# A change to a kernel

A Trainium2 kernel in raw Bass. Each change is traced through the code before it is run; then its result is given, and at the end why.

## The inputs

From the reference program:

~~~python
kernel_name = 'mk_conv_seq_d2_conv_nhwc512_r2_66afb5'
~~~

The reference program's inputs, by name, type and shape:

~~~text
x: float32 [2, 32, 32, 256]
L0_conv_gamma: float32 [256]
L0_conv_beta: float32 [256]
L0_conv_wq: float32 [256, 256]
L0_conv_bq: float32 [256]
L0_conv_wk: float32 [256, 256]
L0_conv_bk: float32 [256]
L0_conv_wv: float32 [256, 256]
L0_conv_bv: float32 [256]
L0_conv_wp: float32 [256, 256]
L0_conv_bp: float32 [256]
L1_conv_gn_gamma: float32 [256]
L1_conv_gn_beta: float32 [256]
L1_conv_wq: float32 [256, 256]
L1_conv_bq: float32 [256]
L1_conv_wk: float32 [256, 256]
L1_conv_bk: float32 [256]
L1_conv_wv: float32 [256, 256]
L1_conv_bv: float32 [256]
L1_conv_wo: float32 [256, 256]
L1_conv_bo: float32 [256]
~~~

## The kernel

This version passes the check below. Parts that the changes do not touch are left out, as marked.

~~~python
from contextlib import ExitStack
import concourse.bass as bass
from concourse import mybir
F32 = mybir.dt.float32
F32R = mybir.dt.float32r
ALU = mybir.AluOpType
ACT = mybir.ActivationFunctionType
AX_X = mybir.AxisListType.X
P = 128
GROUPS = 32
EPS = (1e-5, 1e-6)
BANK = 512
VECTORS = ("gamma", "beta", "bv", "bq", "bk", "bp")
WIDE = VECTORS[3:]
def two_attention_layers(nc, x, layers, vectors, out):
    IMAGES, N, C = x.shape
    LAYERS = len(layers)
    UNITS = IMAGES * LAYERS
    KC = C // P
    NB = N // P
    HALVES = N // BANK
    CHUNKS = UNITS * HALVES
    QB = BANK // P
    PER_GROUP = C // GROUPS
    WX = C + 2
    VX = 2 * C + 2
    SCALE = C ** -0.5
    NV = len(VECTORS)
    NR = NB // 2
    TQ = KC * HALVES
    RING = 4
    TILES = 12
# ... lines 33 to 35 left out
    out_rows = out.rearrange("b (p k) c -> b p k c", k=NB)
    def tile_of(c, kb):
        return (c * NB + kb) % TILES
    ring_order = []
    for u in range(UNITS):
        ring_order += [("t", u, 0, k) for k in range(KC)]
        ring_order += [("V", u, m) for m in range(NB)]
        ring_order += [("S", 2 * u, kb) for kb in range(NB)]
        ring_order += [("t", u, 1, k) for k in range(KC)]
        ring_order += [("S", 2 * u + 1, kb) for kb in range(NB)]
    ring_place = {tile: n for n, tile in enumerate(ring_order)}
    with ExitStack() as ctx:
        def sb(name, shape, dt=F32, stack=ctx):
            return stack.enter_context(nc.sbuf_tensor(name, shape, dt))
        def ps(name):
            return ctx.enter_context(nc.psum_tensor(name, [P, BANK], F32))
        def sem(name):
            return ctx.enter_context(nc.semaphore(name))
# ... lines 54 to 71 left out
        V = [sb(f"V{i}", [P, NB, VX], F32R) for i in range(2)]
        w_row = sb("w_row", [P, NB])
        R = sb("R", [P, BANK])
# ... lines 75 to 77 left out
        M = sb("M", [P, BANK])
        S = sb("S", [P, TILES, BANK])
# ... lines 80 to 105 left out
        ring = [ps(f"ring{i}") for i in range(RING)]
        O = [ps(f"O{i}") for i in range(2)]
        X = ps("X")
        Z = ps("Z")
        def bank_of(*tile):
            return ring[ring_place[tile] % RING]
        ld_x = [[sem(f"ld_x{b}_{r}") for r in range(NR)] for b in range(IMAGES)]
        ld_w = {(l, k): sem(f"ld_{k}{l}") for l in range(LAYERS) for k in ("wq", "wk", "wv", "wp")}
        ld_vec = sem("ld_vec")
        ld_wide = [sem(f"ld_wide{l}") for l in range(LAYERS)]
# ... lines 116 to 142 left out
        ac_S = sem("ac_S")
# ... lines 144 to 156 left out
        dv_V = sem("dv_V")
# ... lines 158 to 161 left out
        dv_P = sem("dv_P")
        dv_inv = sem("dv_inv")
        dv_O = sem("dv_O")
        AGGR, DEV, DEV2, VARC, VARE, R0SQ, RERR, RSTD, GAIN, GMUL, SHIFT = range(1, 12)
        STAT = SHIFT
        def shifted_by_vector(c, kb):
            return c == CHUNKS - 1 and kb % 2 == 1
        every_tile = [(c, kb) for c in range(CHUNKS) for kb in range(NB)]
        def count_D(c, kb):
            mine = shifted_by_vector(c, kb)
            done = every_tile[:c * NB + kb + 1]
            return (dv_D if mine else po_D), sum(shifted_by_vector(*t) == mine for t in done)
        def count_R(c, kb):
            return c * (NB - 1) + kb
        block = ctx.enter_context(nc.Block())
        @block.sync
        def _(sp):
            def load_image(b):
                for r in range(NR):
                    sp.dma_start(xnat[:, b, 2 * r:2 * r + 2, :], x_rows[b, :, 2 * r:2 * r + 2, :]
                                 ).then_inc(ld_x[b][r], 16)
            def load_weights(l, names):
                for name in names:
                    sp.dma_start(w_raw[l, name][:], layers[l][name].rearrange("(k p) d -> p k d", p=P)
                                 ).then_inc(ld_w[l, name], 16)
            def load_wide(l):
                at = VECTORS.index(WIDE[0])
                sp.dma_start(wide[:, l], vectors_of_layer[:, l, at:at + len(WIDE), :].to_broadcast([P, len(WIDE), C])
                             ).then_inc(ld_wide[l], 16)
            load_weights(0, ("wq", "wk"))
            load_image(0)
            load_weights(0, ("wv", "wp"))
            load_weights(1, ("wq", "wk"))
            load_wide(0)
            load_weights(1, ("wv", "wp"))
            load_wide(1)
            load_image(1)
            for u in range(UNITS - IMAGES, UNITS):
                for i in range(NB):
                    sp.wait_ge(dv_O, u * NB + i + 1)
                    sp.dma_start(out_rows[u % IMAGES, :, i, :], xnat[:, u % IMAGES, i, :]).then_inc(stored, 16)
            sp.wait_ge(stored, 16 * IMAGES * NB)
        @block.gpsimd
        def _(pool):
            nc.gpsimd.memset(ident[:], 1.0).then_inc(po_const, 1)
            nc.gpsimd.memset(group_mean[:], 1.0 / PER_GROUP).then_inc(po_const, 1)
            pool.wait_ge(po_const, 2)
            nc.gpsimd.affine_select(out=ident[:], in_=ident[:], compare_op=ALU.is_equal, fill=0.0, base=0,
                                    pattern=[[-1, P]], channel_multiplier=1).then_inc(po_const, 1)
            gv = group_mean[:, :].rearrange("p (g j) -> p g j", j=PER_GROUP)
            nc.gpsimd.affine_select(out=gv, in_=gv, compare_op=ALU.is_ge, fill=0.0, base=0,
                                    pattern=[[-PER_GROUP, P // PER_GROUP], [0, PER_GROUP]],
                                    channel_multiplier=1).then_inc(po_const, 1)
            pool.wait_ge(po_const, 4)
            nc.gpsimd.affine_select(out=gv, in_=gv, compare_op=ALU.is_ge, fill=0.0, base=PER_GROUP - 1,
                                    pattern=[[PER_GROUP, P // PER_GROUP], [0, PER_GROUP]],
                                    channel_multiplier=-1).then_inc(po_const, 1)
            def power(v):
                pool.wait_ge(dv_stat, v * STAT + VARE)
                nc.gpsimd.tensor_tensor(r0[:], var_e[:], minus_half[:], ALU.pow).then_inc(po_r0, 1)
            def residual(u, i):
                pool.wait_ge(pe_xT, u * NR + i // 2 + 1)
                rows = xnat[:, u % IMAGES, i, :]
                nc.gpsimd.tensor_tensor(rows, rows, out_bias[:, u // IMAGES, :], ALU.add).then_inc(po_resid, 1)
            def shifted(c, kb):
                pool.wait_ge(ac_M, c + 1)
                tile = S[:, tile_of(c, kb), :]
                nc.gpsimd.tensor_tensor(tile, tile, M[:], ALU.add).then_inc(po_D, 1)
            pool.wait_ge(dv_const, 1)
            pool.wait_ge(dv_vec, 1)
            for l in range(LAYERS):
                nc.gpsimd.tensor_copy(wkT_bk[:, l, :, C], vec_cols[:, :, l * NV + VECTORS.index("bk")]
                                      ).then_inc(po_bk, 1)
            power(0)
            pool.wait_ge(dv_ob, 1)
            for u in range(UNITS):
                for i in range(NB):
                    residual(u, i)
                for kb in range(NB):
                    shifted(2 * u, kb)
                    if u < UNITS - 1 and kb == (4 if u == 0 else NB - 1):
                        power(u + 1)
                for kb in range(NB):
                    if not shifted_by_vector(2 * u + 1, kb):
                        shifted(2 * u + 1, kb)
        @block.scalar
        def _(act):
            act.dma_start(vec_rows[:], vectors).then_inc(ld_vec, 16)
            def raw_rows(v, r, bank):
                act.wait_ge(pe_xT, v * NR + r + 1)
                if v:
                    act.wait_ge(dv_xl, v * TQ)
                nc.scalar.copy(xraw[:, :, 2 * r * P:2 * (r + 1) * P], bank[:, :].rearrange("p (k n) -> p k n", k=KC)
                               ).then_inc(ac_xT, 1)
# ... lines 256 to 265 left out
            def Wx_high(l, k):
                bank = ring[2 + k][:, 0:C] if l == 0 else X[:, k * C:(k + 1) * C]
                act.wait_ge(pe_Wx, KC * l + (k + 1 if l == 0 else KC))
                nc.scalar.copy(Wx_hi[:, l, k, 0:C], bank).then_inc(ac_Wx, 1)
            def xn_high(v, q):
                h, k = divmod(q, KC)
                if v:
                    act.wait_ge(pe_S, v * 2 * NB)
                act.wait_ge(dv_xn, v * TQ + q + 1)
                cols = slice(h * BANK, (h + 1) * BANK)
                nc.scalar.copy(xn_hi[:, k, cols], xraw[:, k, cols]).then_inc(ac_xh, 1)
# ... lines 277 to 293 left out
            for k in range(KC):
                Wx_high(1, k)
            def t_high(u, h, k):
                act.wait_ge(pe_t, u * TQ + h * KC + k + 1)
                nc.scalar.activation(t_hi[:, k, h * BANK:(h + 1) * BANK], bank_of("t", u, h, k)[:], ACT.Identity,
                                     bias=att[:, u // IMAGES, U0 + k:U0 + k + 1]).then_inc(ac_t, 1)
            def v_high(u, m):
                if u >= 2:
                    act.wait_ge(pe_O, 2 * (u - 1) * QB)
                act.wait_ge(pe_V, u * NB + m + 1)
                nc.scalar.copy(V[u % 2][:, m, 0:C], bank_of("V", u, m)[:, 0:C]).then_inc(ac_V, 1)
            def score_copy(c, kb):
                if c * NB + kb >= TILES:
                    act.wait_ge(dv_P, c * NB + kb - TILES + 1)
                act.wait_ge(pe_S, c * NB + kb + 1)
                nc.scalar.copy(S[:, tile_of(c, kb), :], bank_of("S", c, kb)[:]).then_inc(ac_S, 1)
            def maxima(c):
                if c:
                    act.wait_ge(*count_D(c - 1, NB - 1))
                act.wait_ge(pe_M, c + 1)
                nc.scalar.copy(M[:], X[:]).then_inc(ac_M, 1)
            def exponentials(c, kb):
                if c * NB + kb >= TILES:
                    act.wait_ge(pe_O, ((c * NB + kb - TILES) // NB + 1) * QB)
                act.wait_ge(*count_D(c, kb))
                tile = tile_of(c, kb)
                nc.scalar.activation(P_hi[:, tile, :], S[:, tile, :], ACT.Exp)
                nc.scalar.activation(S[:, tile, :], S[:, tile, :], ACT.Exp).then_inc(ac_P, 1)
            for u in range(UNITS):
                before, first, second = 2 * u - 1, 2 * u, 2 * u + 1
                more = u < UNITS - 1
                for k in range(KC):
                    t_high(u, 0, k)
                if u:
                    exponentials(before, 3)
                for m in range(NB):
                    v_high(u, m)
                    if u and m == 3:
                        exponentials(before, 4)
                for kb in range(NB):
                    score_copy(first, kb)
                    if u and kb in (0, 2, 4):
                        exponentials(before, 5 + kb // 2)
                    if more and kb in (3, 6):
                        raw_rows(u + 1, kb // 3 - 1, Z)
                if u:
                    maxima(first)
                    exponentials(first, 0)
                    exponentials(first, 1)
                    if more:
                        raw_rows(u + 1, 2, Z)
                    exponentials(first, 2)
                for k in range(KC):
                    t_high(u, 1, k)
                if u:
                    exponentials(first, 3)
                elif more:
                    raw_rows(u + 1, 2, Z)
                for kb in range(NB):
                    score_copy(second, kb)
                    if kb == 0:
                        if more:
                            raw_rows(u + 1, 3, Z)
                        if not u:
                            maxima(first)
                    elif u and kb in (1, 2, 4, 5):
                        exponentials(first, {1: 4, 2: 5, 4: 6, 5: 7}[kb])
                    elif not u:
                        exponentials(first, kb - 1)
                if not u:
                    exponentials(first, NB - 1)
                if more:
                    for q in range(TQ):
                        xn_high(u + 1, q)
                maxima(second)
                for kb in range(3):
                    exponentials(second, kb)
            for kb in range(3, NB):
                exponentials(CHUNKS - 1, kb)
        @block.vector
        def _(dve):
# ... lines 375 to 382 left out
            dve.wait_ge(dv_const, 1)
            def statistics_of(v, r):
                dve.wait_ge(ac_xT, v * NR + r + 1)
                for k in range(KC):
                    last = nc.vector.bn_stats(bn[:, k, r, :], xraw[:, k, 2 * r * P:2 * (r + 1) * P])
                last.then_inc(dv_bn, 1)
# ... lines 389 to 396 left out
            def Wx_low(l, k):
                bank = ring[2 + k][:, 0:C] if l == 0 else X[:, k * C:(k + 1) * C]
                dve.wait_ge(ac_Wx, KC * l + (k + 1 if l == 0 else KC))
                nc.vector.tensor_tensor(Wx_lo[:, l, k, 0:C], bank, Wx_hi[:, l, k, 0:C].bitcast(F32), ALU.subtract
                                        ).then_inc(dv_Wx, 1)
# ... lines 402 to 407 left out
            def output_bias(l):
                dve.wait_ge(ld_wide[l], 16)
                dve.wait_ge(pe_ob, LAYERS)
                nc.vector.tensor_tensor(out_bias[:, l, :], Z[:, l * C:(l + 1) * C], wide[:, l, WIDE.index("bp"), :],
                                        ALU.add).then_inc(dv_ob, 1)
            def channel_statistics(v):
                dve.wait_ge(dv_bn, v * NR + NR)
                for k in range(KC):
                    last = nc.vector.bn_aggr(mv[:, k, :], bn[:, k, :, :].rearrange("p b s -> p (b s)"))
                last.then_inc(dv_stat, 1)
            def group_deviation(v):
                at = v * STAT
                dve.wait_ge(pe_gm, v + 1)
                nc.vector.tensor_copy(gmean[:], Z[:, 0:KC])
                dve.wait_ge(dv_stat, at + AGGR)
                nc.vector.tensor_tensor(dev[:], mv[:, :, 0], Z[:, 0:KC], ALU.subtract).then_inc(dv_stat, 1)
                dve.wait_ge(dv_stat, at + DEV)
                nc.vector.tensor_tensor(dev2[:], dev[:], dev[:], ALU.mult).then_inc(dv_stat, 1)
                dve.wait_ge(dv_stat, at + DEV2)
                nc.vector.tensor_tensor(var_c[:], dev2[:], mv[:, :, 1], ALU.add).then_inc(dv_stat, 1)
            def variance(v):
                dve.wait_ge(pe_gv, v + 1)
                nc.vector.tensor_scalar(var_e[:], Z[:, 0:KC], eps[:, v // IMAGES:v // IMAGES + 1], None, ALU.add
                                        ).then_inc(dv_stat, 1)
            def affine_map(v):
                at = v * STAT
                gamma, beta = (vec_cols[:, :, (v // IMAGES) * NV + n] for n in range(2))
                dve.wait_ge(po_r0, v + 1)
                nc.vector.tensor_tensor(r0sq[:], r0[:], r0[:], ALU.mult).then_inc(dv_stat, 1)
                dve.wait_ge(dv_stat, at + R0SQ)
                nc.vector.scalar_tensor_tensor(r_err[:], r0sq[:], -0.5, var_e[:], ALU.mult, ALU.mult
                                               ).then_inc(dv_stat, 1)
                dve.wait_ge(dv_stat, at + RERR)
                nc.vector.scalar_tensor_tensor(rstd[:], r_err[:], 1.5, r0[:], ALU.add, ALU.mult).then_inc(dv_stat, 1)
                dve.wait_ge(dv_stat, at + RSTD)
                nc.vector.tensor_tensor(gain[:], rstd[:], gamma, ALU.mult).then_inc(dv_stat, 1)
                dve.wait_ge(dv_stat, at + GAIN)
                nc.vector.tensor_tensor(gain_mean[:], gain[:], gmean[:], ALU.mult).then_inc(dv_stat, 1)
                dve.wait_ge(dv_stat, at + GMUL)
                nc.vector.tensor_tensor(shift[:], beta, gain_mean[:], ALU.subtract).then_inc(dv_stat, 1)
            def normalise(v):
                dve.wait_ge(dv_stat, v * STAT + SHIFT)
                for q in range(TQ):
                    h, k = divmod(q, KC)
                    cols = slice(h * BANK, (h + 1) * BANK)
                    nc.vector.tensor_scalar(xraw[:, k, cols], xraw[:, k, cols], gain[:, k:k + 1], shift[:, k:k + 1],
                                            ALU.mult, ALU.add).then_inc(dv_xn, 1)
            def xn_low(v, q):
                h, k = divmod(q, KC)
                cols = slice(h * BANK, (h + 1) * BANK)
                dve.wait_ge(ac_xh, v * TQ + q + 1)
                nc.vector.tensor_tensor(xn_lo[:, k, cols], xraw[:, k, cols], xn_hi[:, k, cols].bitcast(F32),
                                        ALU.subtract).then_inc(dv_xl, 1)
# ... lines 461 to 487 left out
            for k in range(KC):
                Wx_low(1, k)
            def t_low(u, h, k):
                dve.wait_ge(ac_t, u * TQ + h * KC + k + 1)
                cols = slice(h * BANK, (h + 1) * BANK)
                nc.vector.scalar_tensor_tensor(t_lo[:, k, cols], bank_of("t", u, h, k)[:],
                                               att[:, u // IMAGES, U0 + k:U0 + k + 1],
                                               t_hi[:, k, cols].bitcast(F32), ALU.add, ALU.subtract).then_inc(dv_t, 1)
            def v_low(u, m):
                bank = bank_of("V", u, m)
                dve.wait_ge(ac_V, u * NB + m + 1)
                nc.vector.tensor_tensor(V[u % 2][:, m, C + 2:VX], bank[:, 0:C], V[u % 2][:, m, 0:C].bitcast(F32),
                                        ALU.subtract)
                nc.vector.tensor_scalar(w_row[:, m:m + 1], bank[:, C:C + 1], att[:, u // IMAGES, D0:D0 + 1], None,
                                        ALU.add).then_inc(dv_V, 1)
            def running_max(c, kb):
                dve.wait_ge(ac_S, c * NB + kb + 1)
                if kb > 1:
                    dve.wait_ge(dv_R, count_R(c, kb - 1))
                earlier = R[:] if kb > 1 else S[:, tile_of(c, 0), :]
                nc.vector.tensor_tensor(R[:], earlier, S[:, tile_of(c, kb), :], ALU.max).then_inc(dv_R, 1)
            def query_shift(c):
                dve.wait_ge(pe_R, c + 1)
                nc.vector.tensor_reduce(neg_max[:], X[:, :].rearrange("p (j n) -> p j n", j=QB), AX_X, ALU.max,
                                        negate=True).then_inc(dv_max, 1)
                dve.wait_ge(dv_V, (c // 2 + 1) * NB)
                w = w_row[:, (c % 2) * QB:(c % 2 + 1) * QB]
                dve.wait_ge(dv_max, c + 1)
                nc.vector.tensor_tensor(neg_less[:], neg_max[:], w, ALU.subtract).then_inc(dv_shift, 1)
                dve.wait_ge(dv_shift, 2 * c + 1)
                nc.vector.tensor_tensor(neg_shift[:], neg_less[:], w, ALU.add).then_inc(dv_shift, 1)
            def shifted(c, kb):
                dve.wait_ge(ac_M, c + 1)
                tile = S[:, tile_of(c, kb), :]
                nc.vector.tensor_tensor(tile, tile, M[:], ALU.add).then_inc(dv_D, 1)
            def p_low(c, kb):
                dve.wait_ge(ac_P, c * NB + kb + 1)
                tile = tile_of(c, kb)
                nc.vector.tensor_tensor(P_lo[:, tile, :], S[:, tile, :], P_hi[:, tile, :].bitcast(F32), ALU.subtract
                                        ).then_inc(dv_P, 1)
            def output(c, j, bank):
                n = c * QB + j
                inv = row_inv[:, n % 2:n % 2 + 1]
                dve.wait_ge(pe_O, n + 1)
                nc.vector.reciprocal(inv, bank[:, C:C + 1]).then_inc(dv_inv, 1)
                dve.wait_ge(po_resid, n + 1)
                dve.wait_ge(dv_inv, n + 1)
                rows = xnat[:, (c // 2) % IMAGES, (c % 2) * QB + j, :]
                nc.vector.scalar_tensor_tensor(rows, bank[:, 0:C], inv, rows, ALU.mult, ALU.add).then_inc(dv_O, 1)
            for u in range(UNITS):
                before, first, second = 2 * u - 1, 2 * u, 2 * u + 1
                more = u < UNITS - 1
                for k in range(KC):
                    t_low(u, 0, k)
                if u:
                    p_low(before, 3)
                for m in range(NB):
                    v_low(u, m)
                    if u and m == 3:
                        p_low(before, 4)
                for kb in range(NB):
                    if kb:
                        running_max(first, kb)
                    if u and kb in (0, 2, 4):
                        p_low(before, 5 + kb // 2)
                    if more and kb in (3, 6):
                        statistics_of(u + 1, kb // 3 - 1)
                if u:
                    output(before, 0, O[0])
                    query_shift(first)
                    output(before, 1, O[1])
                    p_low(first, 0)
                    output(before, 2, O[0])
                    p_low(first, 1)
                    if more:
                        statistics_of(u + 1, 2)
                    output(before, 3, O[1])
                    p_low(first, 2)
                for k in range(KC):
                    t_low(u, 1, k)
                if u:
                    p_low(first, 3)
                else:
                    query_shift(first)
                    statistics_of(u + 1, 2)
                for kb in range(1, NB):
                    running_max(second, kb)
                    if kb == 1 and more:
                        statistics_of(u + 1, 3)
                        channel_statistics(u + 1)
                    if u and kb in (1, 2, 4, 5):
                        p_low(first, {1: 4, 2: 5, 4: 6, 5: 7}[kb])
                    if not u and kb > 1:
                        p_low(first, kb - 2)
                    if more and kb == 3:
                        group_deviation(u + 1)
                    if more and kb == 5:
                        variance(u + 1)
                if more:
                    affine_map(u + 1)
                    normalise(u + 1)
                if not u:
                    p_low(first, NB - 2)
                    p_low(first, NB - 1)
                output(first, 0, O[0])
                query_shift(second)
                if more:
                    xn_low(u + 1, 0)
                    xn_low(u + 1, 1)
                output(first, 1, O[1])
                if more:
                    xn_low(u + 1, 2)
                    xn_low(u + 1, 3)
                else:
                    shifted(second, 1)
                    shifted(second, 3)
                p_low(second, 0)
                output(first, 2, O[0])
                if not more:
                    shifted(second, 5)
                    shifted(second, 7)
                p_low(second, 1)
                output(first, 3, O[1])
                p_low(second, 2)
            for kb in range(3, NB):
                p_low(CHUNKS - 1, kb)
            for j in range(QB):
                output(CHUNKS - 1, j, ring[j])
        @block.tensor
        def _(pe):
            def transpose_weight(l, n):
                name, bank = (("wq", O[0]), ("wk", O[1]), ("wv", X))[n]
                pe.wait_ge(ld_w[l, name], 16)
                if l:
                    pe.wait_ge(ac_wT, n + 1)
                elif name == "wv":
                    pe.wait_ge(dv_vec, 1)
                for kd in range(KC):
                    for kc in range(KC):
                        last = nc.tensor.transpose(bank[:, kd * C + kc * P:kd * C + (kc + 1) * P],
                                                   w_raw[l, name][:, kc, kd * P:(kd + 1) * P], ident[:])
                last.then_inc(pe_wT, 1)
# ... lines 630 to 637 left out
            def Wx_product(l, mc):
                pe.wait_ge(ac_wT, 3 * l + 3)
                pe.wait_ge(ld_w[l, "wp"], 16)
                if l == 0:
                    pe.wait_ge(ac_xT, NR - KC + mc + 1)
                bank = ring[2 + mc][:, 0:C] if l == 0 else X[:, mc * C:(mc + 1) * C]
                for kd in range(KC):
# ... lines 645 to 654 left out
            def transpose_rows(bank, v, r):
# ... lines 656 to 659 left out
                last.then_inc(pe_xT, 1)
            def mean_of_groups(v):
                pe.wait_ge(ac_xT, v * NR + NR)
                pe.wait_ge(dv_stat, v * STAT + AGGR)
                nc.tensor.matmul(Z[:, 0:KC], group_mean[:], mv[:, :, 0], start=True, stop=True).then_inc(pe_gm, 1)
            def variance_of_groups(v):
                pe.wait_ge(dv_stat, v * STAT + VARC)
                nc.tensor.matmul(Z[:, 0:KC], group_mean[:], var_c[:], start=True, stop=True).then_inc(pe_gv, 1)
# ... lines 668 to 699 left out
            def wait_for_bank(*tile):
                n = ring_place[tile] - RING
                if n < 0:
                    return
                kind, *at = ring_order[n]
                if kind == "t":
                    pe.wait_ge(dv_t, at[0] * TQ + at[1] * KC + at[2] + 1)
                elif kind == "V":
                    pe.wait_ge(dv_V, at[0] * NB + at[1] + 1)
                else:
                    pe.wait_ge(ac_S, at[0] * NB + at[1] + 1)
            def t_product(u, h, k):
                l = u // IMAGES
                if k == 0:
                    pe.wait_ge(dv_xl, u * TQ + (h + 1) * KC)
                wait_for_bank("t", u, h, k)
                bank = bank_of("t", u, h, k)
                cols = slice(h * BANK, (h + 1) * BANK)
                mine = slice(k * P, (k + 1) * P)
                for kc in range(KC):
                    nc.tensor.matmul(bank[:], A_lo[:, l, kc, mine], xn_hi[:, kc, cols], start=(kc == 0), stop=False)
                    nc.tensor.matmul(bank[:], A_hi[:, l, kc, mine], xn_lo[:, kc, cols], start=False, stop=False)
                    last = nc.tensor.matmul(bank[:], A_hi[:, l, kc, mine], xn_hi[:, kc, cols],
                                            start=False, stop=(kc == KC - 1))
                last.then_inc(pe_t, 1)
            def values(u, m):
                l = u // IMAGES
                wait_for_bank("V", u, m)
                pe.wait_ge(dv_xl, u * TQ + (m // QB + 1) * KC)
                bank = bank_of("V", u, m)[:, 0:WX]
                rows = slice(m * P, (m + 1) * P)
                for kc in range(KC):
                    nc.tensor.matmul(bank, xn_lo[:, kc, rows], Wx_hi[:, l, kc, :], start=(kc == 0), stop=False)
                    nc.tensor.matmul(bank, xn_hi[:, kc, rows], Wx_lo[:, l, kc, :], start=False, stop=False)
                    last = nc.tensor.matmul(bank, xn_hi[:, kc, rows], Wx_hi[:, l, kc, :],
                                            start=False, stop=(kc == KC - 1))
                last.then_inc(pe_V, 1)
            def scores(c, kb):
                u, h = divmod(c, 2)
                pe.wait_ge(dv_t, u * TQ + (h + 1) * KC)
                wait_for_bank("S", c, kb)
                bank = bank_of("S", c, kb)
                keys = slice(kb * P, (kb + 1) * P)
                cols = slice(h * BANK, (h + 1) * BANK)
                for kc in range(KC):
                    nc.tensor.matmul(bank[:], xn_lo[:, kc, keys], t_hi[:, kc, cols], start=(kc == 0), stop=False)
                    nc.tensor.matmul(bank[:], xn_hi[:, kc, keys], t_lo[:, kc, cols], start=False, stop=False)
                    last = nc.tensor.matmul(bank[:], xn_hi[:, kc, keys], t_hi[:, kc, cols],
                                            start=False, stop=(kc == KC - 1))
                last.then_inc(pe_S, 1)
            def next_rows(v, r):
                if r == 0:
                    pe.wait_ge(dv_stat, (v - 1) * STAT + VARE)
                    pe.wait_ge(dv_ob, LAYERS)
                else:
                    pe.wait_ge(ac_xT, v * NR + r)
                if v < IMAGES:
                    pe.wait_ge(ld_x[v][r], 16)
                else:
                    pe.wait_ge(dv_O, (v - IMAGES) * NB + 2 * r + 2)
                transpose_rows(Z, v, r)
            def maxima_by_query(c):
                pe.wait_ge(dv_R, count_R(c, NB - 1))
                if c:
                    pe.wait_ge(ac_M, c)
                else:
                    pe.wait_ge(dv_Wx, LAYERS * KC)
                for j in range(QB):
                    last = nc.tensor.transpose(X[:, j * P:(j + 1) * P], R[:, j * P:(j + 1) * P], ident[:])
                last.then_inc(pe_R, 1)
            def shift_to_all(c):
                pe.wait_ge(dv_shift, 2 * c + 2)
                for j in range(QB):
                    last = nc.tensor.transpose(X[:, j * P:(j + 1) * P], neg_shift[:, j:j + 1].to_broadcast([P, P]),
                                               ident[:])
                last.then_inc(pe_M, 1)
            def attend(c, j, kb, bank):
                v, tile, mine = V[(c // 2) % 2], tile_of(c, kb), slice(j * P, (j + 1) * P)
                nc.tensor.matmul(bank[:, 0:C + 2], P_hi[:, tile, mine], v[:, kb, 0:C + 2], start=(kb == 0), stop=False)
                nc.tensor.matmul(bank[:, 0:C], P_hi[:, tile, mine], v[:, kb, C + 2:VX], start=False, stop=False)
                last = nc.tensor.matmul(bank[:, 0:C + 2], P_lo[:, tile, mine], v[:, kb, 0:C + 2],
                                        start=False, stop=(kb == NB - 1))
                if kb == NB - 1:
                    last.then_inc(pe_O, 1)
            def attend_begin(c, j):
                if j == 0:
                    pe.wait_ge(dv_P, (c + 1) * NB)
                if c * QB + j >= 2:
                    pe.wait_ge(dv_O, c * QB + j - 1)
                else:
                    pe.wait_ge(dv_A, LAYERS * KC)
            def attention(c, following, v):
                for j in range(QB):
                    attend_begin(c, j)
                    for kb in range(NB):
                        if j == 1 and kb == 4:
                            shift_to_all(following)
                        attend(c, j, kb, O[j % 2])
                    if j == 0:
                        maxima_by_query(following)
                    if j == 2 and v is not None:
                        next_rows(v, 2)
            for u in range(UNITS):
                before, first, second = 2 * u - 1, 2 * u, 2 * u + 1
                more = u < UNITS - 1
                for k in range(KC):
                    t_product(u, 0, k)
                for m in range(NB):
                    values(u, m)
                for kb in range(NB):
                    scores(first, kb)
                    if more and kb in (2, 5):
                        next_rows(u + 1, kb // 3)
                if u:
                    attention(before, first, u + 1 if more else None)
                for k in range(KC):
                    t_product(u, 1, k)
                if not u:
                    maxima_by_query(first)
                    next_rows(u + 1, 2)
                for kb in range(NB):
                    scores(second, kb)
                    if kb == 0:
                        if more:
                            next_rows(u + 1, 3)
                        if not u:
                            shift_to_all(first)
                    if more and kb == 2:
                        mean_of_groups(u + 1)
                    if more and kb == 4:
                        variance_of_groups(u + 1)
                attention(first, second, None)
            last_chunk = CHUNKS - 1
            pe.wait_ge(ac_S, CHUNKS * NB)
            for kb in range(NB):
                pe.wait_ge(dv_P, last_chunk * NB + kb + 1)
                for j in range(QB):
                    attend(last_chunk, j, kb, ring[j])
_L0 = {"gamma": "L0_conv_gamma", "beta": "L0_conv_beta", "wq": "L0_conv_wq", "bq": "L0_conv_bq", "wk": "L0_conv_wk",
       "bk": "L0_conv_bk", "wv": "L0_conv_wv", "bv": "L0_conv_bv", "wp": "L0_conv_wp", "bp": "L0_conv_bp"}
_L1 = {"gamma": "L1_conv_gn_gamma", "beta": "L1_conv_gn_beta", "wq": "L1_conv_wq", "bq": "L1_conv_bq",
       "wk": "L1_conv_wk", "bk": "L1_conv_bk", "wv": "L1_conv_wv", "bv": "L1_conv_bv", "wp": "L1_conv_wo",
       "bp": "L1_conv_bo"}
def kernel(**inputs):
# ... lines 844 to 849 left out
    def dram(name, a):
        a = _np.ascontiguousarray(a)
        arrays[f"in_{name}"] = a
        return nc.dram_tensor(f"in_{name}", a.shape, _mybir.dt.from_np(a.dtype), kind="ExternalInput").ap()
# ... lines 854 to 856 left out
    out = nc.dram_tensor("out_0", inputs["x"].shape, _mybir.dt.float32, kind="ExternalOutput").ap()
# ... lines 858 to 862 left out
~~~

## The check

Each version is built for the chip and then run in the instruction-level simulator with its race detector on. The run must end, and the outputs must be finite and agree with the reference within bounds. A version can fail by a data race, a semaphore race, a deadlock, NaN or inf, wrong values, a read of memory that it has not written, or a refusal by the build. The simulator fills memory that was never written with NaN and refuses most reads of bytes that still belong to an earlier tile. The race detector takes semaphore waits and drains, with what follows from them, as order. Queue order serves between TensorE's matmuls and transposes, except in the row-tile case below; on another engine it does not order a compute instruction's write after an earlier compute instruction's read, whatever the distance. It also counts as data races, when nothing orders them, two engines on one PSUM bank and 32-partition quadrant, reads included; two matmuls from different row tiles of one tiling mode into one bank and quadrant; and two Pool instructions in which different Q7 cores both read or both write the same 16 partitions, the cores being counted from each operand's start partition. A wait on an engine's compute instruction covers its earlier compute instructions. Most reads of SBUF or PSUM bytes last written under another tensor's name are refused, padding included.

## Change 1, to the kernel above

~~~diff
--- before.py
+++ after.py
@@ -36,13 +36,20 @@
     out_rows = out.rearrange("b (p k) c -> b p k c", k=NB)
     def tile_of(c, kb):
         return (c * NB + kb) % TILES
-    ring_order = []
-    for u in range(UNITS):
-        ring_order += [("t", u, 0, k) for k in range(KC)]
+    ring_order = [("t", 0, h, k) for h in range(HALVES) for k in range(KC)]
+    ring_order += [("S", 0, kb) for kb in range(NB)]
+    ring_order += [("V", 0, m) for m in range(NB)]
+    ring_order += [("S", 1, kb) for kb in range(NB)]
+    ring_order += [("O", 0, j) for j in range(2)]
+    ring_order += [("t", 1, 0, k) for k in range(KC)]
+    for u in range(1, UNITS):
         ring_order += [("V", u, m) for m in range(NB)]
         ring_order += [("S", 2 * u, kb) for kb in range(NB)]
         ring_order += [("t", u, 1, k) for k in range(KC)]
         ring_order += [("S", 2 * u + 1, kb) for kb in range(NB)]
+        if u < UNITS - 1:
+            ring_order += [("t", u + 1, 0, k) for k in range(KC)]
+    ring_order += [("O", CHUNKS - 1, j) for j in range(QB)]
     ring_place = {tile: n for n, tile in enumerate(ring_order)}
     with ExitStack() as ctx:
         def sb(name, shape, dt=F32, stack=ctx):
@@ -109,6 +116,8 @@
         Z = ps("Z")
         def bank_of(*tile):
             return ring[ring_place[tile] % RING]
+        def output_bank(c, j):
+            return bank_of("O", c, j) if ("O", c, j) in ring_place else O[j % 2]
         ld_x = [[sem(f"ld_x{b}_{r}") for r in range(NR)] for b in range(IMAGES)]
         ld_w = {(l, k): sem(f"ld_{k}{l}") for l in range(LAYERS) for k in ("wq", "wk", "wv", "wp")}
         ld_vec = sem("ld_vec")
@@ -233,14 +242,15 @@
                 nc.gpsimd.tensor_copy(wkT_bk[:, l, :, C], vec_cols[:, :, l * NV + VECTORS.index("bk")]
                                       ).then_inc(po_bk, 1)
             power(0)
+            power(1)
             pool.wait_ge(dv_ob, 1)
             for u in range(UNITS):
                 for i in range(NB):
                     residual(u, i)
                 for kb in range(NB):
                     shifted(2 * u, kb)
-                    if u < UNITS - 1 and kb == (4 if u == 0 else NB - 1):
-                        power(u + 1)
+                if 0 < u < UNITS - 1:
+                    power(u + 1)
                 for kb in range(NB):
                     if not shifted_by_vector(2 * u + 1, kb):
                         shifted(2 * u + 1, kb)
@@ -319,55 +329,66 @@
                 tile = tile_of(c, kb)
                 nc.scalar.activation(P_hi[:, tile, :], S[:, tile, :], ACT.Exp)
                 nc.scalar.activation(S[:, tile, :], S[:, tile, :], ACT.Exp).then_inc(ac_P, 1)
-            for u in range(UNITS):
+            for h in range(HALVES):
+                for k in range(KC):
+                    t_high(0, h, k)
+            for kb in range(NB):
+                score_copy(0, kb)
+                if kb < NR:
+                    raw_rows(1, kb, Z)
+            for m in range(NB):
+                v_high(0, m)
+            score_copy(1, 0)
+            maxima(0)
+            for kb in range(1, NB):
+                score_copy(1, kb)
+                exponentials(0, kb - 1)
+            exponentials(0, NB - 1)
+            for q in range(TQ):
+                xn_high(1, q)
+            maxima(1)
+            exponentials(1, 0)
+            for k in range(KC):
+                t_high(1, 0, k)
+            exponentials(1, 1)
+            exponentials(1, 2)
+            for u in range(1, UNITS):
                 before, first, second = 2 * u - 1, 2 * u, 2 * u + 1
                 more = u < UNITS - 1
-                for k in range(KC):
-                    t_high(u, 0, k)
-                if u:
-                    exponentials(before, 3)
                 for m in range(NB):
                     v_high(u, m)
-                    if u and m == 3:
-                        exponentials(before, 4)
+                    if m in (2, 5):
+                        exponentials(before, 3 + m // 3)
                 for kb in range(NB):
                     score_copy(first, kb)
-                    if u and kb in (0, 2, 4):
+                    if kb in (0, 2, 4):
                         exponentials(before, 5 + kb // 2)
                     if more and kb in (3, 6):
                         raw_rows(u + 1, kb // 3 - 1, Z)
-                if u:
-                    maxima(first)
-                    exponentials(first, 0)
-                    exponentials(first, 1)
-                    if more:
-                        raw_rows(u + 1, 2, Z)
-                    exponentials(first, 2)
-                for k in range(KC):
-                    t_high(u, 1, k)
-                if u:
-                    exponentials(first, 3)
-                elif more:
+                maxima(first)
+                exponentials(first, 0)
+                if more:
                     raw_rows(u + 1, 2, Z)
+                exponentials(first, 1)
+                t_high(u, 1, 0)
+                exponentials(first, 2)
+                t_high(u, 1, 1)
                 for kb in range(NB):
                     score_copy(second, kb)
-                    if kb == 0:
-                        if more:
-                            raw_rows(u + 1, 3, Z)
-                        if not u:
-                            maxima(first)
-                    elif u and kb in (1, 2, 4, 5):
-                        exponentials(first, {1: 4, 2: 5, 4: 6, 5: 7}[kb])
-                    elif not u:
-                        exponentials(first, kb - 1)
-                if not u:
-                    exponentials(first, NB - 1)
+                    if kb == 0 and more:
+                        raw_rows(u + 1, 3, Z)
+                    if 1 <= kb <= 5:
+                        exponentials(first, 2 + kb)
                 if more:
                     for q in range(TQ):
                         xn_high(u + 1, q)
                 maxima(second)
-                for kb in range(3):
-                    exponentials(second, kb)
+                exponentials(second, 0)
+                exponentials(second, 1)
+                if more:
+                    for k in range(KC):
+                        t_high(u + 1, 0, k)
+                exponentials(second, 2)
             for kb in range(3, NB):
                 exponentials(CHUNKS - 1, kb)
         @block.vector
@@ -525,8 +546,8 @@
                 tile = tile_of(c, kb)
                 nc.vector.tensor_tensor(P_lo[:, tile, :], S[:, tile, :], P_hi[:, tile, :].bitcast(F32), ALU.subtract
                                         ).then_inc(dv_P, 1)
-            def output(c, j, bank):
-                n = c * QB + j
+            def output(c, j):
+                n, bank = c * QB + j, output_bank(c, j)
                 inv = row_inv[:, n % 2:n % 2 + 1]
                 dve.wait_ge(pe_O, n + 1)
                 nc.vector.reciprocal(inv, bank[:, C:C + 1]).then_inc(dv_inv, 1)
@@ -534,85 +555,100 @@
                 dve.wait_ge(dv_inv, n + 1)
                 rows = xnat[:, (c // 2) % IMAGES, (c % 2) * QB + j, :]
                 nc.vector.scalar_tensor_tensor(rows, bank[:, 0:C], inv, rows, ALU.mult, ALU.add).then_inc(dv_O, 1)
-            for u in range(UNITS):
+            for h in range(HALVES):
+                for k in range(KC):
+                    t_low(0, h, k)
+            for kb in range(1, NB):
+                running_max(0, kb)
+                if kb <= NR:
+                    statistics_of(1, kb - 1)
+                if kb == NR:
+                    channel_statistics(1)
+                if kb == 6:
+                    group_deviation(1)
+            for m in range(QB):
+                v_low(0, m)
+            variance(1)
+            query_shift(0)
+            for m in range(QB, NB):
+                v_low(0, m)
+            affine_map(1)
+            for kb in range(1, NB):
+                running_max(1, kb)
+                p_low(0, kb - 1)
+                if kb == 3:
+                    normalise(1)
+            p_low(0, NB - 1)
+            query_shift(1)
+            for q in range(TQ):
+                xn_low(1, q)
+            p_low(1, 0)
+            for k in range(KC):
+                t_low(1, 0, k)
+            for j in range(QB):
+                output(0, j)
+            p_low(1, 1)
+            p_low(1, 2)
+            for u in range(1, UNITS):
                 before, first, second = 2 * u - 1, 2 * u, 2 * u + 1
                 more = u < UNITS - 1
-                for k in range(KC):
-                    t_low(u, 0, k)
-                if u:
-                    p_low(before, 3)
                 for m in range(NB):
                     v_low(u, m)
-                    if u and m == 3:
-                        p_low(before, 4)
+                    if m in (2, 5):
+                        p_low(before, 3 + m // 3)
                 for kb in range(NB):
                     if kb:
                         running_max(first, kb)
-                    if u and kb in (0, 2, 4):
+                    if kb in (0, 2, 4):
                         p_low(before, 5 + kb // 2)
                     if more and kb in (3, 6):
                         statistics_of(u + 1, kb // 3 - 1)
-                if u:
-                    output(before, 0, O[0])
-                    query_shift(first)
-                    output(before, 1, O[1])
-                    p_low(first, 0)
-                    output(before, 2, O[0])
-                    p_low(first, 1)
-                    if more:
-                        statistics_of(u + 1, 2)
-                    output(before, 3, O[1])
-                    p_low(first, 2)
-                for k in range(KC):
-                    t_low(u, 1, k)
-                if u:
-                    p_low(first, 3)
-                else:
-                    query_shift(first)
+                output(before, 0)
+                query_shift(first)
+                output(before, 1)
+                p_low(first, 0)
+                output(before, 2)
+                if more:
                     statistics_of(u + 1, 2)
+                p_low(first, 1)
+                t_low(u, 1, 0)
+                p_low(first, 2)
+                t_low(u, 1, 1)
+                output(before, 3)
                 for kb in range(1, NB):
                     running_max(second, kb)
                     if kb == 1 and more:
                         statistics_of(u + 1, 3)
                         channel_statistics(u + 1)
-                    if u and kb in (1, 2, 4, 5):
-                        p_low(first, {1: 4, 2: 5, 4: 6, 5: 7}[kb])
-                    if not u and kb > 1:
-                        p_low(first, kb - 2)
-                    if more and kb == 3:
+                    if kb <= 5:
+                        p_low(first, 2 + kb)
+                    if more and kb == 4:
                         group_deviation(u + 1)
-                    if more and kb == 5:
-                        variance(u + 1)
                 if more:
+                    variance(u + 1)
                     affine_map(u + 1)
                     normalise(u + 1)
-                if not u:
-                    p_low(first, NB - 2)
-                    p_low(first, NB - 1)
-                output(first, 0, O[0])
+                output(first, 0)
                 query_shift(second)
                 if more:
-                    xn_low(u + 1, 0)
-                    xn_low(u + 1, 1)
-                output(first, 1, O[1])
+                    for q in range(TQ):
+                        xn_low(u + 1, q)
+                output(first, 1)
+                if not more:
+                    for kb in (1, 3, 5, 7):
+                        shifted(second, kb)
+                p_low(second, 0)
+                output(first, 2)
+                p_low(second, 1)
                 if more:
-                    xn_low(u + 1, 2)
-                    xn_low(u + 1, 3)
-                else:
-                    shifted(second, 1)
-                    shifted(second, 3)
-                p_low(second, 0)
-                output(first, 2, O[0])
-                if not more:
-                    shifted(second, 5)
-                    shifted(second, 7)
-                p_low(second, 1)
-                output(first, 3, O[1])
+                    for k in range(KC):
+                        t_low(u + 1, 0, k)
+                output(first, 3)
                 p_low(second, 2)
             for kb in range(3, NB):
                 p_low(CHUNKS - 1, kb)
             for j in range(QB):
-                output(CHUNKS - 1, j, ring[j])
+                output(CHUNKS - 1, j)
         @block.tensor
         def _(pe):
             def transpose_weight(l, n):
@@ -706,6 +742,8 @@
                     pe.wait_ge(dv_t, at[0] * TQ + at[1] * KC + at[2] + 1)
                 elif kind == "V":
                     pe.wait_ge(dv_V, at[0] * NB + at[1] + 1)
+                elif kind == "O":
+                    pe.wait_ge(dv_O, at[0] * QB + at[1] + 1)
                 else:
                     pe.wait_ge(ac_S, at[0] * NB + at[1] + 1)
             def t_product(u, h, k):
@@ -773,68 +811,97 @@
                     last = nc.tensor.transpose(X[:, j * P:(j + 1) * P], neg_shift[:, j:j + 1].to_broadcast([P, P]),
                                                ident[:])
                 last.then_inc(pe_M, 1)
-            def attend(c, j, kb, bank):
+            def attend(c, j, kb):
                 v, tile, mine = V[(c // 2) % 2], tile_of(c, kb), slice(j * P, (j + 1) * P)
+                bank = output_bank(c, j)
                 nc.tensor.matmul(bank[:, 0:C + 2], P_hi[:, tile, mine], v[:, kb, 0:C + 2], start=(kb == 0), stop=False)
                 nc.tensor.matmul(bank[:, 0:C], P_hi[:, tile, mine], v[:, kb, C + 2:VX], start=False, stop=False)
                 last = nc.tensor.matmul(bank[:, 0:C + 2], P_lo[:, tile, mine], v[:, kb, 0:C + 2],
                                         start=False, stop=(kb == NB - 1))
                 if kb == NB - 1:
                     last.then_inc(pe_O, 1)
-            def attend_begin(c, j):
-                if j == 0:
-                    pe.wait_ge(dv_P, (c + 1) * NB)
-                if c * QB + j >= 2:
+            def wait_for_output_bank(c, j):
+                if ("O", c, j) in ring_place:
+                    wait_for_bank("O", c, j)
+                elif c:
                     pe.wait_ge(dv_O, c * QB + j - 1)
                 else:
                     pe.wait_ge(dv_A, LAYERS * KC)
-            def attention(c, following, v):
+            def attention(c, following, before_last):
+                pe.wait_ge(dv_P, (c + 1) * NB)
                 for j in range(QB):
-                    attend_begin(c, j)
+                    wait_for_output_bank(c, j)
                     for kb in range(NB):
-                        if j == 1 and kb == 4:
-                            shift_to_all(following)
-                        attend(c, j, kb, O[j % 2])
+                        attend(c, j, kb)
                     if j == 0:
                         maxima_by_query(following)
-                    if j == 2 and v is not None:
-                        next_rows(v, 2)
-            for u in range(UNITS):
+                    if j == 1:
+                        shift_to_all(following)
+                    if j == 2:
+                        before_last()
+            def attention_by_keys(c, kb):
+                pe.wait_ge(dv_P, c * NB + kb + 1)
+                for j in range(QB):
+                    if kb == 0:
+                        wait_for_output_bank(c, j)
+                    attend(c, j, kb)
+            for h in range(HALVES):
+                for k in range(KC):
+                    t_product(0, h, k)
+            for kb in range(NB):
+                scores(0, kb)
+                if kb < NR:
+                    next_rows(1, kb)
+                if kb == 5:
+                    mean_of_groups(1)
+            variance_of_groups(1)
+            for m in range(NB):
+                values(0, m)
+                if m == 3:
+                    maxima_by_query(0)
+                if m == 6:
+                    shift_to_all(0)
+            for kb in range(NB):
+                scores(1, kb)
+            for kb in range(NB):
+                attention_by_keys(0, kb)
+                if kb == 3:
+                    maxima_by_query(1)
+                if kb == 5:
+                    shift_to_all(1)
+                if kb == 6:
+                    for k in range(KC):
+                        t_product(1, 0, k)
+            for u in range(1, UNITS):
                 before, first, second = 2 * u - 1, 2 * u, 2 * u + 1
                 more = u < UNITS - 1
-                for k in range(KC):
-                    t_product(u, 0, k)
                 for m in range(NB):
                     values(u, m)
                 for kb in range(NB):
                     scores(first, kb)
                     if more and kb in (2, 5):
                         next_rows(u + 1, kb // 3)
-                if u:
-                    attention(before, first, u + 1 if more else None)
-                for k in range(KC):
-                    t_product(u, 1, k)
-                if not u:
-                    maxima_by_query(first)
-                    next_rows(u + 1, 2)
+                def rows_and_second_half():
+                    if more:
+                        next_rows(u + 1, 2)
+                    for k in range(KC):
+                        t_product(u, 1, k)
+                attention(before, first, rows_and_second_half)
                 for kb in range(NB):
                     scores(second, kb)
-                    if kb == 0:
-                        if more:
-                            next_rows(u + 1, 3)
-                        if not u:
-                            shift_to_all(first)
-                    if more and kb == 2:
+                    if kb == 0 and more:
+                        next_rows(u + 1, 3)
+                    if more and kb == 3:
                         mean_of_groups(u + 1)
-                    if more and kb == 4:
+                    if more and kb == 6:
                         variance_of_groups(u + 1)
-                attention(first, second, None)
-            last_chunk = CHUNKS - 1
-            pe.wait_ge(ac_S, CHUNKS * NB)
+                def next_first_half():
+                    if more:
+                        for k in range(KC):
+                            t_product(u + 1, 0, k)
+                attention(first, second, next_first_half)
             for kb in range(NB):
-                pe.wait_ge(dv_P, last_chunk * NB + kb + 1)
-                for j in range(QB):
-                    attend(last_chunk, j, kb, ring[j])
+                attention_by_keys(CHUNKS - 1, kb)
 _L0 = {"gamma": "L0_conv_gamma", "beta": "L0_conv_beta", "wq": "L0_conv_wq", "bq": "L0_conv_bq", "wk": "L0_conv_wk",
        "bk": "L0_conv_bk", "wv": "L0_conv_wv", "bv": "L0_conv_bv", "wp": "L0_conv_wp", "bp": "L0_conv_bp"}
 _L1 = {"gamma": "L1_conv_gn_gamma", "beta": "L1_conv_gn_beta", "wq": "L1_conv_wq", "bq": "L1_conv_bq",
~~~

### Trace

**Step 1. Hunks in order.**
- `ring_order`: unit 0 becomes t, S0, V0, S1, then two "O" tiles and t(1,0). Later units carry t(u+1,0), and four "O" tiles close the list. This touches PSUM `ring[0..3]`.
- `output_bank(c, j)`: gives a ring bank if ("O",c,j) is in the ring, else `O[j % 2]`.
- Pool: `power(1)` moves ahead of the residuals, later ones after `shifted(2u, ·)`. It touches `r0`, `var_e`, `po_r0`.
- Scalar: unit 0 has its own sequence, later units are reordered. It touches `t_hi`, `V`, `S`, `M`, `xraw`, `xn_hi`.
- Vector `output(c, j)`: the bank comes from `output_bank`.
- Vector main sequence: unit 0 is unrolled separately. It touches `dv_V`, `dv_R`, `dv_P`, `dv_shift`, `dv_stat`, `dv_O`.
- `wait_for_bank`: gains an "O" branch on `dv_O`.
- Tensor: `attention`, `attention_by_keys` and a separate unit 0 sequence.

**Step 2. Constants.** The transposes fill one bank with `kd * C + kc * P`, which matches C = 256 and KC = 2. The unit indices fit IMAGES = 2, LAYERS = 2, UNITS = 4, with N = 1024: NB = 8, HALVES = 2, QB = 4, NR = 4, TQ = 4, CHUNKS = 8. The deciding count below needs only QB < NB, and NB = N/128 with QB = 4 and HALVES = 2 gives 8.

**Step 3. Ring places.** t(0,·,·) take 0..3, S(0,0..7) 4..11, V(0,0..7) 12..19, S(1,·) 20..27, O(0,0) 28, O(0,1) 29, t(1,0,·) 30 and 31, V(1,·) 32..39. At the end S(7,·) takes 106..113 and O(7,·) 114..117. The Tensor issue order for unit 0 is t, scores(0), values(0), scores(1), attention, with t(1,0) inside it. Does O(0,0) meet a live bank? Place 24 is S(1,4), so `wait_for_bank` waits `ac_S >= 13`, and the scalar copy is that tile's last bank reader. V(1,0) at 32 waits on place 28 with `dv_O >= 1`, which is output n = 0. The last O tiles wait for `ac_S` 61..64. These places are consistent.

**Step 4. Rows of unit 1, early.** `next_rows(1, 0)` waits `dv_stat >= VARE` and `dv_ob`. `raw_rows(1, kb)` waits `dv_xl >= 4`, so `xraw` is overwritten only after unit 0's lows have been read. `next_rows(1, r)` for r > 0 waits `ac_xT >= 4 + r`, which frees Z. `mean_of_groups(1)` waits `ac_xT >= 8` and `dv_stat >= 12`, the latter from `channel_statistics(1)` at vector kb = 4. The vector needs only scores 0..4 and the rows for that, all issued before the mean. `group_deviation(1)` follows at kb = 6. `variance_of_groups(1)` waits `dv_stat >= 15`, after both vector reads of Z. No cycle appears here.

**Step 5. `power(1)` on Pool.** It waits `dv_stat >= 11 + 5 = 16`, produced by `variance(1)`. That stands on the vector after v_low(0,0..3) and before `query_shift(0)`. Unit 0's reads of `r0` lie behind counts of at most 11, so the write to `r0` is ordered.

**Step 6. Vector, first values of unit 0.** The new code reads:
`for m in range(QB): v_low(0, m)`
`variance(1)`
`query_shift(0)`
`for m in range(QB, NB): v_low(0, m)`
Each `v_low` ends with one `.then_inc(dv_V, 1)`. After m = 0, 1, 2, 3 the value is 4. What does `query_shift(0)` need?

It first waits `pe_R >= 1`. `maxima_by_query(0)` is issued after values(0,3) and waits `dv_R >= 7` and `dv_Wx`; running_max(0,1..7) stands ahead, so this is met. The `tensor_reduce` runs and `dv_max` becomes 1. The next line is
`dve.wait_ge(dv_V, (c // 2 + 1) * NB)`
which for c = 0 is `dv_V >= 8`. The value is 4, and the four missing increments come from v_low(0,4..7), behind this wait in the same vector stream.

**Step 7. Could the wait have changed, or `dv_V` be raised elsewhere?** The hunks at old lines 319 and 525 leave a constant offset of 21 between them (329 + 66 against 319 + 55, and 546 against 525). `query_shift` therefore stands unchanged. The printed producer of `dv_V` is `v_low` only. `wait_for_bank` compares it with `at[0] * NB + at[1] + 1`, a count that starts at zero for V(0,0). A further increment in the omitted preamble would let bank waits pass before `v_low` reads and is not indicated by any line. In the old order all eight `v_low(0, m)` came before `query_shift(first)`, so the same threshold was reached.

**Step 8. State when it stops.** Vector: at `dv_V >= 8` with value 4. Tensor: values(0,4), (0,5), (0,6) wait for places 12, 13, 14, that is `dv_V >= 1, 2, 3`, and run. Then `shift_to_all(0)` at m = 6 waits `dv_shift >= 2`, which only the rest of `query_shift(0)` gives. Scalar: v_high(0,7) waits `pe_V >= 8`, which stays at 7. Pool: after `power(1)` and the residuals, `shifted(0, 0)` waits `ac_M >= 1`, from `maxima(0)` later on the scalar stream. Sync: waits on `dv_O`. No engine can move. Even if the Tensor engine went on, the vector's wait on its own later work would remain.

**Step 9. Anything met earlier?** X, first used by `maxima_by_query(0)`, is behind `dv_Wx >= 4`. V(0,0) at place 12 waits `ac_S >= 5` for place 8, S(0,4). `statistics_of(1, ·)` rewrites `bn` after unit 0's aggregation, whose `dv_stat` count was waited for in the statistics chain. `t_high` and `t_low` for h = 1 use banks 2 and 3 on `pe_t` and `ac_t`. S tiles 0..7 are first uses. The pre-existing helper operands are unchanged up to this point, and `output_bank` yields legal fp32 PSUM banks.

**Step 10. Weighing.** The preamble's omitted parts (transpose_rows, output_bias, weight products) are not altered and are not judged. The self-wait in `query_shift(0)` does not depend on timing: it holds on every schedule and comes before any output is stored. Later attention hunks are never reached. The forecast is a hang, with the vector waiting for `dv_V` 8 at 4.

Verdict before the run: it deadlocks (chance of passing: 3 in 100).

### Result

The version deadlocked.

~~~text
DeadlockException: Deadlock detected!
simulate(): machine quiescent with 37 timeline(s) still parked — deadlock:
  core 0 I-1161: parked on SemWait { wait: SyncWait { sync_type: semaphore, id: 160, ant_name: Some("dv_V"), wait_mode: sem_ge_imm, wait_value: Some(8), wait_reg: None }, receive_overhead_ns: 11 }
  core 0 I-138: parked on SemWait { wait: SyncWait { sync_type: semaphore, id: 147, ant_name: Some("ac_M"), wait_mode: sem_ge_imm, wait_value: Some(1), wait_reg: None }, receive_overhead_ns: 35 }
  core 0 I-2175: parked on SemWait { wait: SyncWait { sync_type: semaphore, id: 163, ant_name: Some("dv_shift"), wait_mode: sem_ge_imm, wait_value: Some(2), wait_reg: None }, receive_overhead_ns: 29 }
[cut]
~~~

## Trying a fix

Step 6 found this fault: I-1161 parks on `dv_V` at 8 with 4 counted, hence `dv_shift` 2 and `ac_M` 1. The repair must count only the `w_row` columns read; moving `query_shift(0)` later would still block `shift_to_all(0)`, which precedes `values(0, 7)`.

~~~diff
--- before.py
+++ after.py
@@ -532,5 +532,5 @@
                 nc.vector.tensor_reduce(neg_max[:], X[:, :].rearrange("p (j n) -> p j n", j=QB), AX_X, ALU.max,
                                         negate=True).then_inc(dv_max, 1)
-                dve.wait_ge(dv_V, (c // 2 + 1) * NB)
+                dve.wait_ge(dv_V, (c // 2) * NB + (c % 2 + 1) * QB)
                 w = w_row[:, (c % 2) * QB:(c % 2 + 1) * QB]
                 dve.wait_ge(dv_max, c + 1)
~~~

For c = 0 the threshold becomes 4, already issued, and covers `w_row` columns 0 to 3. For odd chunks it equals the old one; for later even chunks the `pe_R` wait, through `dv_R`, covers every `v_low` anyway. Bank, tile and `dv_O` counts of the later hunks recount without a cycle, and `row_inv` reuse is ordered by the intervening `dv_inv` wait. The remaining risk is a race in the hunks never reached, or one resting on left-out preamble lines. Chance of passing: 86 in 100.

The patched version passed the check.

The run confirms that the lower threshold frees the stream and that the whole schedule then passes; it was not run on a chip. The patch cures the fault: the wait still covers each `w_row` column that `query_shift` reads, adds no order and gives up no part of the change. The try's "must" is too strong: moving `query_shift(0)` behind `v_low(0, 7)` and also `shift_to_all(0)` behind `values(0, 7)` would by the code's counts remove this wait cycle too; that was not run. No other printed place needs the same mending. The reordered hunks passed only together, so none is proven alone.

## Why change 1 failed

The deciding rule is the code's count: a stream cannot pass a wait whose increments only its own later instructions give.

Before the change, all eight `v_low(u, m)` were issued ahead of `query_shift(first)`, so a threshold of the whole unit was harmless.

A chip would hang too (not run); the Trainium skill's page on debugging hangs names unsatisfiable semaphore waits as a usual cause.

The trace in hindsight. The forecast was right; steps 6 and 8 decided it. Step 9 is false in "X, first used by `maxima_by_query(0)`": `transpose_weight` already writes X for `wv`, and `Wx_low(1, k)` reads it. The wait `dv_Wx >= 4` guards that earlier use. Step 7 inferred the unchanged `query_shift` from hunk offsets; the line that the patch removes shows the old threshold in the failing version. Its other doubt, unseen `dv_V` increments in left-out lines, is settled as far as the hang goes: the park shows that there were fewer than four of them. The ring places and statistics counts of steps 3 to 5 recount correctly, and the patched version passed with them as they stand.

To carry over. When a reordering splits a loop of producers around a consumer on the same engine, compare the count reached at that point with the threshold inside the unchanged helper, and follow the waits of the other engines in between. The threshold must cover every slice that the consumer reads, unless another wait or a drain already does; it may count more only where those increments can arrive without the consumer.
